# A change to a kernel

A Trainium2 kernel in Tile. Each change is traced through the code before it is run; then its result is given, and at the end why.

## The inputs

From the reference program:

~~~python
kernel_name = 'mk_seq_preln_d1_jaxref_r8_71c02e'
~~~

The reference program's inputs, by name, type and shape:

~~~text
L0_attn_x: float32 [2, 1024, 256]
L0_attn_q_kernel: float32 [256, 256]
L0_attn_k_kernel: float32 [256, 64]
L0_attn_v_kernel: float32 [256, 64]
L0_attn_out_kernel: float32 [256, 256]
L0_ffn_gate_w: float32 [60, 256]
L0_ffn_shared_gate_w: float32 [1, 256]
L0_ffn_w13: float32 [60, 352, 256]
L0_ffn_w2: float32 [60, 256, 176]
L0_ffn_se_gate_up_w: float32 [1408, 256]
L0_ffn_se_down_w: float32 [256, 704]
~~~

## The kernel

This version passes the check below. Parts that the changes do not touch are left out, as marked.

~~~python
from contextlib import ExitStack
import concourse.bass as bass
import concourse.tile as tile
from concourse import mybir
from concourse.masks import make_identity
from concourse._compat import with_exitstack
F32 = mybir.dt.float32
BF16 = mybir.dt.bfloat16
I32 = mybir.dt.int32
AF = mybir.ActivationFunctionType
ALU = mybir.AluOpType
AX = mybir.AxisListType
PSUM = bass.MemoryType.PSUM
P = 128
B, T, C = 2, 1024, 256
NT = B * T // P
TPB = T // P
NH, NKV, H = 16, 4, 16
G = NH // NKV
CC = C // P
QB = 512
NQ = T // QB
E, I = 60, 176
ISH = 704
NC2 = -(-ISH // P)
TOPK = 4
IB = I - P
W1C = 2 * P + 64 + IB
LN_EPS = 1e-5
RMS_EPS = 1e-6
FB = 512
RB = 4
SE = 8
CAPS = [208] * (SE + 6) + [176] * 10 + [160] * 8 + [144] * 6 + [128] * 22
CAP = max(CAPS)
SP = CAP // 2
ES = NT * P
OB = -(-(ES - min(CAPS)) // P)
SLT, TOK = C, C + TOPK
XA = 4
XR = C + 16
NEWTON = 3
LEAD = 2**18
NONE = 1e6
# ... lines 45 to 59 left out
):
# ... lines 61 to 63 left out
    def pool(name, bufs, side="left", space=None):
        kw = {"side": side} if space is None else {"space": space}
        s = ExitStack()
        return s.enter_context(tc.tile_pool(name=name, bufs=bufs, reuse_waits="tile", **kw)), s
    const = ctx.enter_context(tc.tile_pool(name="const", bufs=1, side="left"))
    small = ctx.enter_context(tc.tile_pool(name="small", bufs=4, side="left"))
    wpool = ctx.enter_context(tc.tile_pool(name="wpool", bufs=SE, side="left"))
    acc = const.tile([P, NT, C], F32, name="acc")
    ident = const.tile([P, P], F32, name="ident")
    wgate_sb = const.tile([P, CC, E + 1], F32, name="wgate_sb")
    dram = ctx.enter_context(tc.tile_pool(name="dram", bufs=1, space=bass.MemoryType.DRAM))
    xg = dram.tile([E * ES + 2 * P, XR], F32, name="xg")
    yt = dram.tile([TOPK * NT * P, C], F32, name="yt")
    def row_stats(src, mv, i):
        st = small.tile([P, nc.vector.BN_STATS_DIM], F32, tag="st", name=f"st{i}")
        nc.vector.bn_stats(st, src)
        nc.vector.bn_aggr(mv, st)
    def rsqrt_of(dst, var, eps, n):
        rows = eps if isinstance(eps, tuple) else (eps,)
        dims = [P, n] if len(rows) == 1 else [P, len(rows), n]
        v = small.tile(dims, F32, tag=f"rs_v{len(rows)}", name="rs_v")
        y = small.tile(dims, F32, tag=f"rs_y{len(rows)}", name="rs_y")
        t = small.tile(dims, F32, tag=f"rs_t{len(rows)}", name="rs_t")
        if len(rows) == 1:
            nc.vector.tensor_scalar_add(v, var, eps)
        else:
            for k, f in enumerate(rows):
                nc.vector.tensor_scalar_add(v[:, k, :], var[:, k, :], f)
        nc.vector.tensor_scalar(
            y.bitcast(I32), v.bitcast(I32), -0.5, 1597463007.0, ALU.mult, ALU.add
        )
        for k in range(NEWTON):
            nc.vector.tensor_mul(t, y, y)
            nc.vector.scalar_tensor_tensor(t, t, -0.5, v, ALU.mult, ALU.mult)
            nc.vector.scalar_tensor_tensor(
                dst if k == NEWTON - 1 else y, t, 1.5, y, ALU.add, ALU.mult
            )
    for a, b in ((0, 2), (2, 4), (4, 8), (8, NT)):
        nc.sync.dma_start(acc[:, a:b, :], xt[:, a:b, :])
    make_identity(nc, ident)
    ends_of, ends_s = pool("ends", 1, "right")
    att, att_s = pool("att", 1, "right")
    pj, pj_s = pool("pj", 2, "right")
    wqkv_sb = pj.tile([P, CC, NH * H + 2 * NKV * H], F32, name="wqkv_sb", bufs=1)
    nc.scalar.dma_start(wqkv_sb, wqkv.rearrange("(c p) n -> p c n", p=P))
    rope_sb = pj.tile([P, TPB, 2 * H], F32, name="rope_sb", bufs=1)
    nc.scalar.dma_start(rope_sb, rope)
    odd_sb = const.tile([P, 1], I32, name="odd_sb")
    nc.sync.dma_start(odd_sb, odd)
    wout_sb = ends_of.tile([P, G // 2, C], F32, name="wout_sb")
    nc.sync.dma_start(wout_sb, wout)
    nc.sync.dma_start(wgate_sb, wgate.rearrange("(c p) n -> p c n", p=P))
    tri_sb = const.tile([P, P], F32, name="tri_sb")
    nc.sync.dma_start(tri_sb, tri)
    qpad = [pj.tile([P, G, NKV, 32], F32, name=f"qpad{i}", bufs=1) for i in range(2)]
    kpad = [pj.tile([P, RB, NKV, 32], F32, name=f"kpad{i}", bufs=1) for i in range(2)]
    vaug = att.tile([P, NT, NKV, 3 * H], F32, name="vaug")
    for t in (kpad[0], qpad[0], qpad[1]):
        nc.gpsimd.memset(t, 0.0)
    nc.gpsimd.memset(vaug[:, :, :, H : 2 * H], 1.0)
    nc.gpsimd.memset(kpad[1], 0.0)
    void = pj.tile([SP, 2, XR], F32, name="void", bufs=1)
    nc.gpsimd.memset(void, 0.0)
    nc.gpsimd.memset(void[:, :, TOK : TOK + 1], NONE)
    for e in range(E):
        rows = xg[e * ES : e * ES + CAP, :].rearrange("(t p) c -> p t c", p=SP)
        nc.sync.dma_start(rows, void)
    ws = []
    for e in range(SE):
        ws.append(wpool.tile([P, CC * W1C + 2 * C], F32, tag="w", name=f"w{e}"))
        nc.sync.dma_start(ws[e], wexp[e])
    zero = pj.tile([P, 2, C], F32, name="zero", bufs=1)
    nc.gpsimd.memset(zero, 0.0)
    for i in range(TOPK * NT // 2):
        rows = yt[2 * i * P : 2 * (i + 1) * P, :].rearrange("(t p) c -> p t c", p=P)
        nc.sync.dma_start(rows, zero)
    base = const.tile([P, E], F32, name="base")
    slotid = const.tile([P, E, 2], F32, name="slotid")
    keyrow = const.tile([P, E], F32, name="keyrow")
    keycol = const.tile([E, 1], F32, name="keycol")
    down = const.tile([E, E], F32, name="down")
    expno = const.tile([E, P], F32, name="expno")
    slot1 = const.tile([P, 1], F32, name="slot1")
    rowno = const.tile([P, OB], F32, name="rowno")
    kplace = const.tile([P, TOPK], F32, name="kplace")
    tokno = const.tile([P, NT], F32, name="tokno")
    for t, pattern, first, by_row in (
        (base, [[ES, E]], 1, 0),
        (keyrow[:, 0:SE], [[-1, SE]], SE, 0),
# ... lines 153 to 158 left out
        (rowno, [[P, OB]], 0, 1),
        (kplace, [[NT * P, TOPK]], 0, 0),
        (tokno, [[P, NT]], 0, 1),
    ):
        nc.gpsimd.iota(
            t,
            pattern,
            base=first,
            channel_multiplier=by_row,
            allow_small_or_imprecise_dtypes=True,
        )
    for t in (keyrow[:, 0:SE], keycol[0:SE, :]):
        nc.gpsimd.tensor_scalar(t, t, LEAD, LEAD, ALU.mult, ALU.add)
    tri_b = const.tile([P, P], BF16, name="tri_b")
    nc.gpsimd.tensor_copy(tri_b, tri_sb)
    ones_b = const.tile([P, P], BF16, name="ones_b")
    nc.gpsimd.memset(ones_b, 1.0)
    ones_f = const.tile([E, P], F32, name="ones_f")
    nc.gpsimd.memset(ones_f, 1.0)
    pad = const.tile([P, RB, 8 - TOPK], F32, name="pad")
    for f in range(8 - TOPK):
        nc.gpsimd.memset(pad[:, :, f : f + 1], -1.0 - f)
    took = const.tile([P, NT, E], BF16, name="took")
    before = const.tile([P, NT + 1, E], BF16, name="before")
    nc.gpsimd.memset(before[:, 0, :], 0.0)
    mv2 = const.tile([P, NT, 2], F32, name="mv2")
    rstd2 = const.tile([P, NT], F32, name="rstd2")
    sg = const.tile([P, NT], F32, name="sg")
    wk = const.tile([P, NT, TOPK], F32, name="wk")
    cnt = const.tile([P, E], F32, name="cnt")
    nblk = const.tile([1, E + 1], I32, name="nblk")
    over = const.tile([P, E], F32, name="over")
    cap0 = const.tile([1, E], I32, name="cap0")
    start = const.tile([P, E], F32, name="start")
    byrank = const.tile([1, E], I32, name="byrank")
    mv = const.tile([P, NT, 2], F32, name="mv")
    rstd = const.tile([P, NT], F32, name="rstd")
    ss = const.tile([P, 2, NT], F32, name="ss")
    rqk = const.tile([P, 2, NT], F32, name="rqk")
    qk0, qk0_s = pool("qk0", 1, "left")
    qT = [(qk0, att)[b].tile([P, G, T], F32, name=f"qT{b}") for b in range(B)]
    kT = [(qk0, att)[b].tile([P, T], F32, name=f"kT{b}") for b in range(B)]
# ... lines 201 to 203 left out
    def bank(n, name):
        return ps_misc.tile([P, n], F32, tag="misc", name=name)
    def any_bank(n, name):
        return ps_sc.tile([P, 2 * QB], F32, tag="sc", name=name)[:, 0:n]
    def project(tiles, bank, first):
        copy = nc.scalar.copy if first else nc.vector.tensor_copy
        of = slice(tiles[0], tiles[-1] + 1)
        set_ = tiles[0] // RB
        b, c0 = tiles[0] // TPB, tiles[0] % TPB * P
        hh = H // 2
        turns = ((0, hh, H), (hh, 0, H + hh))
        for k, i in enumerate(tiles):
            row_stats(acc[:, i, :], mv[:, i, :], i)
            if k % 2 and not first:
                yield
        rsqrt_of(rstd[:, of], mv[:, of, 1], LN_EPS, RB)
        if not first:
            yield
        xn, xnT = {}, {}
        for k, i in enumerate(tiles):
            xn[i] = pj.tile([P, C], F32, tag="xn", bufs=RB, name=f"xn{i}")
            nc.vector.tensor_scalar(
                xn[i], acc[:, i, :], mv[:, i, 0:1], rstd[:, i : i + 1], ALU.subtract, ALU.mult
            )
        yield
        for k in range(0, RB, 2):
            tp = bank(2 * CC * P, f"xtp{tiles[k]}").rearrange("p (t c n) -> p t c n", t=2, c=CC)
            for t in range(2):
                for c in range(CC):
                    nc.tensor.transpose(
                        tp[:, t, c, :], xn[tiles[k + t]][:, c * P : (c + 1) * P], ident
                    )
            both = pj.tile([P, 2, CC, P], F32, tag="xnT", name=f"xnT{tiles[k]}")
            copy(both, tp)
            for t in range(2):
                xnT[tiles[k + t]] = both[:, t]
            yield
        rope_of = rope_sb[:, tiles[0] % TPB : tiles[0] % TPB + RB, :]
        u = pj.tile([P, RB, G + 1, NKV, H], F32, tag="u", name=f"u{set_}")
        t2 = pj.tile([P, RB, NH, H], F32, tag="t2", name=f"t2_{set_}")
        def heads(k):
            return u[:, k, 0:G].rearrange("p j g h -> p (j g) h")
        def cos(k, n):
            return rope_of[:, k, None, 0:H].to_broadcast([P, n, H])
        def turn(k):
            q1 = pj.tile([P, NH, H], F32, tag="q1", name=f"q1_{tiles[k]}")
            nc.vector.tensor_tensor(q1, heads(k), cos(k, NH), ALU.mult)
            nc.vector.tensor_add(t2[:, k], q1, t2[:, k])
        for k, i in enumerate(tiles):
            pq = bank(384, f"pq{i}")
            for c in range(CC):
                nc.tensor.matmul(
                    pq, lhsT=xnT[i][:, c, :], rhs=wqkv_sb[:, c, :], start=c == 0, stop=c == CC - 1
                )
            nc.vector.tensor_copy(u[:, k].rearrange("p j g h -> p (j g h)"), pq[:, 0:320])
            nc.vector.tensor_copy(
                vaug[:, i].rearrange("p g (w h) -> p g w h", w=3)[:, :, 0:3:2, :],
                pq[:, 320:384]
                .rearrange("p (g w h) -> p g w h", g=NKV, w=1)
                .to_broadcast([P, NKV, 2, H]),
            )
            for s, (part, f) in enumerate(
                ((u[:, k, 0:G], 1.0 / (NH * H)), (u[:, k, G], 0.25))
            ):
                sq = pj.tile([P, G, NKV, H], F32, tag="sq", bufs=1, name=f"sq{i}_{s}")
                sq = sq if s == 0 else sq[:, 0]
                if first:
                    nc.scalar.activation(
                        sq, part, AF.Square, scale=f**0.5, accum_out=ss[:, s, i : i + 1]
                    )
                else:
                    nc.vector.scalar_tensor_tensor(
                        sq, part, f, part, ALU.mult, ALU.mult, accum_out=ss[:, s, i : i + 1]
                    )
            for to, fr, s0 in turns:
                nc.gpsimd.tensor_tensor(
                    t2[:, k, :, to : to + hh],
                    heads(k)[:, :, fr : fr + hh],
                    rope_of[:, k, None, s0 : s0 + hh].to_broadcast([P, NH, hh]),
                    ALU.mult,
                )
            if first and k:
                turn(k - 1)
            yield
        k1 = pj.tile([P, RB, NKV, H], F32, tag="k1", bufs=1, name=f"k1_{set_}")
        k2 = pj.tile([P, RB, NKV, H], F32, tag="k2", bufs=1, name=f"k2_{set_}")
        nc.vector.tensor_tensor(
            k1, u[:, :, G], rope_of[:, :, None, 0:H].to_broadcast([P, RB, NKV, H]), ALU.mult
        )
        for to, fr, s0 in turns:
            nc.vector.tensor_tensor(
                k2[:, :, :, to : to + hh],
                u[:, :, G, :, fr : fr + hh],
                rope_of[:, :, None, s0 : s0 + hh].to_broadcast([P, RB, NKV, hh]),
                ALU.mult,
            )
        nc.vector.tensor_add(kpad[set_ % 2][:, :, :, 0:H], k1, k2)
        if first:
            turn(RB - 1)
        tp = bank(RB * P, f"ktp{set_}").rearrange("p (t n) -> p t n", t=RB)
        for k in range(RB):
            nc.tensor.transpose(
                tp[:, k, :], kpad[set_ % 2][:, k].rearrange("p g h -> p (g h)"), ident
            )
        copy(kT[b][:, c0 : c0 + RB * P], tp.rearrange("p t n -> p (t n)"))
        rsqrt_of(rqk[:, :, of], ss[:, :, of], (RMS_EPS, H * RMS_EPS), RB)
        yield
        def queries(k):
            i = tiles[k]
            rq = rqk[:, 0, i : i + 1]
            to = qpad[i % 2][:, :, :, 0:H].rearrange("p j g h -> p (j g) h")
            if first:
                nc.vector.tensor_scalar_mul(to, t2[:, k], rq)
                return
            q1 = pj.tile([P, NH, H], F32, tag="q1", name=f"q1_{i}")
            nc.vector.scalar_tensor_tensor(q1, heads(k), rq, cos(k, NH), ALU.mult, ALU.mult)
            nc.vector.scalar_tensor_tensor(to, t2[:, k], rq, q1, ALU.mult, ALU.add)
        queries(0)
        if not first:
            yield
        for k, i in enumerate(tiles):
            tp = bank(G * P, f"qtp{i}").rearrange("p (j n) -> p j n", j=G)
            for j in range(G):
                nc.tensor.transpose(
                    tp[:, j, :], qpad[i % 2][:, j].rearrange("p g h -> p (g h)"), ident
                )
            copy(qT[b][:, :, c0 + k * P : c0 + (k + 1) * P], tp)
            if k + 1 < RB:
                queries(k + 1)
                yield
    def scores(b, qb, jp, jj, s):
        t0, s0, j = qb * QB, s * P, 2 * jp + jj
        scs = []
        for half in range(2):
            sc = ps_sc.tile([P, 2, QB], F32, tag="sc", name="sc")
            scs.append(sc)
            for gg in range(2):
                r = 32 * (2 * half + gg)
                nc.tensor.matmul(
                    sc[:, gg, :],
                    lhsT=kT[b][r : r + 32, s0 : s0 + P],
                    rhs=qT[b][r : r + 32, j, t0 : t0 + QB],
                    start=True,
                    stop=True,
                )
        es = []
        i = b * TPB + s
        for sc in scs:
            ex = att.tile([P, 2, QB], F32, tag="ex", bufs=4, name="ex")
            nc.scalar.activation(ex, sc, AF.Exp, scale=rqk[:, 1, i : i + 1])
            es.append(ex)
        return es
    SWAP = [(m + H) % 32 for m in range(32)]
    slow = []
    later = []
    num = den = None
    def group_end(av, encT, jp, jj):
        nonlocal num, den
        if jj == 0:
            num = ends_of.tile([P, QB], F32, tag="num", bufs=2, name="num")
            den = ends_of.tile([P, QB], F32, tag="den", bufs=2, name="den")
            nc.vector.tensor_copy(num, av)
            slow.append(lambda d=den, n=num: nc.vector.stream_shuffle(d, n, SWAP))
            return
        while slow:
            slow.pop(0)()
        n, d = num, den
        den2 = ends_of.tile([P, QB], F32, tag="den2", bufs=1, name="den2")
        nc.vector.copy_predicated(n, odd_sb.to_broadcast([P, QB]), av)
        nc.vector.stream_shuffle(den2, av, SWAP)
        slow.append(lambda: nc.vector.copy_predicated(d, odd_sb.to_broadcast([P, QB]), den2))
        for c in range(0, QB, P):
            slow.append(lambda c=c: nc.vector.reciprocal(d[:, c : c + P], d[:, c : c + P]))
        slow.append(lambda: nc.vector.tensor_mul(encT[:, jp, :], n, d))
    def out_step(i, t, encT):
        def step():
            po = bank(2 * C, f"po{i}").rearrange("p (t c) -> p t c", t=2)
            for k in range(2):
                for jp in range(G // 2):
                    nc.tensor.matmul(
                        po[:, k, :],
                        lhsT=encT[:, jp, (t + k) * P : (t + k + 1) * P],
                        rhs=wout_sb[:, jp, :],
                        start=jp == 0,
                        stop=jp == G // 2 - 1,
                    )
            nc.vector.tensor_add(acc[:, i : i + 2, :], po, acc[:, i : i + 2, :])
        return step
    scatters = []
    def route(n, tiles, gap, copy, paced):
        nt = len(tiles)
        of_n = slice(tiles[0], tiles[-1] + 1)
        def rtile(tag, width):
            return rw.tile([P, RB, width], F32, tag=tag, name=f"{tag}{n}")[:, 0:nt, :]
        for k, i in enumerate(tiles):
            row_stats(acc[:, i, :], mv2[:, i, :], i)
            if k % 2:
                yield
        rsqrt_of(rstd2[:, of_n], mv2[:, of_n, 1], LN_EPS, nt)
        yield
        for i in tiles:
            nc.vector.tensor_scalar(
                xs[:, i, 0:C],
                acc[:, i, :],
                mv2[:, i, 0:1],
                rstd2[:, i : i + 1],
                ALU.subtract,
                ALU.mult,
            )
        nc.gpsimd.tensor_copy(xs[:, of_n, TOK], tokno[:, of_n])
        yield
        lg = rtile("lg", E + 1)
        for k in range(0, nt, 2):
            tp = bank(2 * CC * P, f"tp2_{tiles[k]}").rearrange("p (c t n) -> p c t n", c=CC, t=2)
            for t in range(2):
                for c in range(CC):
                    nc.tensor.transpose(
                        tp[:, c, t, :], xs[:, tiles[k + t], c * P : (c + 1) * P], ident
                    )
            copy(
                x2T[:, :, tiles[k] * P : (tiles[k] + 2) * P],
                tp.rearrange("p c t n -> p c (t n)"),
            )
            yield
        lp = bank(nt * 64, f"lg{n}").rearrange("p (t e) -> p t e", t=nt)
        for t, i in enumerate(tiles):
            for c in range(CC):
                nc.tensor.matmul(
                    lp[:, t, 0 : E + 1],
                    lhsT=x2T[:, c, i * P : (i + 1) * P],
# ... lines 434 to 438 left out
        nmx = small.tile([P, RB], F32, tag="nmx", name=f"nmx{n}")[:, 0:nt]
        nc.vector.tensor_reduce(nmx, lg[:, :, 0:E], AX.X, ALU.max)
        ex = rtile("rex", E)
        nc.vector.tensor_tensor(
            ex, lg[:, :, 0:E], nmx[:, :, None].to_broadcast([P, nt, E]), ALU.subtract
        )
        nc.scalar.activation(ex, ex, AF.Exp)
        nc.scalar.activation(sg[:, of_n], lg[:, :, E], AF.Exp, scale=-1.0)
        nc.vector.tensor_scalar_add(sg[:, of_n], sg[:, of_n], 1.0)
        nc.vector.reciprocal(sg[:, of_n], sg[:, of_n])
        yield
        sm = small.tile([P, RB], F32, tag="sm", name=f"sm{n}")[:, 0:nt]
# ... lines 451 to 471 left out
        for _ in range(gap):
# ... lines 473 to 496 left out
        def send(t, k, n):
            i = tiles[t]
            at_ = const.tile([P, n], I32, name=f"idx{i}_{k}")
# ... lines 500 to 521 left out
        def weigh(t, i):
            hit = rw.tile([P, E], F32, tag="hit", name=f"hit{n}")
            for k in range(TOPK):
                nc.vector.scalar_tensor_tensor(
                    hit,
                    slot[:, t, :],
                    at[:, t, k : k + 1],
                    cw[:, t, :],
                    ALU.is_equal,
                    ALU.mult,
                    accum_out=wk[:, i, k : k + 1],
                )
# ... lines 534 to 536 left out
    def count(bank):
# ... lines 538 to 553 left out
        ahead_of = rk.tile([E, E], F32, name="ahead_of")
        nc.vector.tensor_scalar(ahead_of, keyrow[0:E, :], keycol, 1.0, ALU.is_lt, ALU.mult)
        behind_it = rk.tile([E, 1], F32, name="behind_it")
        nc.vector.tensor_reduce(behind_it, ahead_of, AX.X, ALU.add)
        has = rk.tile([E, E], F32, name="has")
        nc.vector.tensor_scalar(has, down, behind_it, 1.0, ALU.is_equal, ALU.mult)
        key["ahead_of"], key["has"] = ahead_of, has
    def ranks(bank):
# ... lines 562 to 576 left out
        rank = rk.tile([P, E], F32, name="rank")
        nc.vector.tensor_copy(rank, who[:, E : 2 * E])
        caps = rk.tile([P, E], F32, name="caps")
        nc.vector.memset(caps, float(min(CAPS)))
        for r in range(1, E):
            if CAPS[r] < CAPS[r - 1]:
                step = rk.tile([P, E], F32, name=f"step{r}")
# ... lines 584 to 590 left out
        more = rk.tile([1, E, OB], F32, name="more_b")
# ... lines 592 to 597 left out
        blks = rk.tile([1, E + 1], F32, name="blks")
# ... lines 599 to 602 left out
    def shared(blocks, sw, ps_sg, ps_so):
        def ups(n, hs):
            for m in range(NC2):
                last = m == NC2 - 1
                ps = []
                for part in range(1 if last else 2):
                    p = ps_sg.tile([P, FB], F32, tag=f"sg{part}", name=f"sg{n}_{m}_{part}")
# ... lines 610 to 627 left out
        def downs(n, hs):
            for t in range(FB // P):
                i = n * (FB // P) + t
                po = ps_so.tile([P, C], F32, tag="so", name=f"so{i}")
# ... lines 632 to 646 left out
        for n in blocks:
            hs = sw.tile([P, NC2, FB], F32, tag="hs", name=f"hs{n}")
# ... lines 649 to 654 left out
    def up(xT, w, h, n, ps_gu, name):
        ab = ps_gu.tile([P, 2, P * 2], F32, tag="gua", name=f"gua{name}")
        ps = {"ga": ab[:, 0, :], "ua": ab[:, 1, :]}
        ps["gub"] = ps_gu.tile([P, P * 2], F32, tag="gub", name=f"gub{name}")
        for part, c0, m in (("ga", 0, P), ("ua", P, P), ("gub", 2 * P, 64 + IB)):
# ... lines 660 to 672 left out
    def send_back(y, at):
        s = nc.gpsimd.indirect_dma_start(
            out=yt[:, :],
            out_offset=bass.IndirectOffsetOnAxis(ap=at, axis=0),
            in_=y,
            in_offset=None,
            bounds_check=TOPK * NT * P - 1,
            oob_is_err=False,
        )
        if scattered:
            tc.declare_no_dep(s.ins, group="back", reason="rows of their own")
        tc.add_to_no_dep_group("back", s.ins)
        scattered.append(s)
    def place(dst, rows, me):
        n = rows.shape[0]
        k0 = small.tile([n, 1], F32, tag="k0", name="k0")
        hit = small.tile([n, TOPK], F32, tag="wh", name="wh")
        nc.vector.scalar_tensor_tensor(
            hit, rows[:, SLT : SLT + TOPK], me, kplace[0:n, :], ALU.is_equal, ALU.mult,
            accum_out=k0,
        )
        nc.vector.tensor_add(dst, k0, rows[:, TOK : TOK + 1])
    order = [
        (b, qb, jp, jj, s)
# ... lines 697 to 699 left out
        for jj in range(2)
        for s in range(TPB)
    ]
    with tc.manual_schedule(engines={mybir.EngineType.PE}), ExitStack() as both:
# ... lines 704 to 707 left out
        )
        def warm(n):
            to = bank(P, "warm")
            for _ in range(n):
                nc.tensor.matmul(to, lhsT=ident, rhs=ident, start=True, stop=True)
        warm(24)
        early = project(range(RB), any_bank, True)
        late = project(range(RB, TPB), bank, False)
        for _ in range(3):
            next(early)
        for _ in range(2):
            next(late)
        for _ in range(RB):
            next(early)
        warm(8)
        next(early)
        warm(12)
        for _ in early:
            pass
        R = len(order)
        RQ = R // (B * NQ)
        behind = [(0, late)]
        for k in (2, 3):
            behind.append((0, project(range(k * RB, (k + 1) * RB), bank, False)))
        ends = []
        def fill(r):
            if ends and ends[0][0] <= r:
                ends.pop(0)[1]()
                return
            while behind and behind[0][0] <= r:
                try:
                    next(behind[0][1])
                    return
                except StopIteration:
                    behind.pop(0)
        encT = av = None
        ahead = scores(*order[0])
        for _ in range(2):
            next(late)
        for r, (b, qb, jp, jj, s) in enumerate(order):
            if r == R // B:
                for _, steps in behind:
                    assert next(steps, R) == R
                behind.clear()
                pj_s.close()
                qk0_s.close()
                fc, fc_s = pool("fc", 1, "left")
                xs = fc.tile([P, NT, XR], F32, name="xs")
                nc.gpsimd.memset(xs[:, :, C:XR], 0.0)
                x2T = fc.tile([P, CC, NT * P], F32, name="x2T")
                ws1_sb = fc.tile([P, CC, 2 * ISH], F32, name="ws1_sb")
                nc.sync.dma_start(ws1_sb, ws1.rearrange("(c p) n -> p c n", p=P))
                ws2_sb = fc.tile([P, NC2, C], F32, name="ws2_sb")
                nc.sync.dma_start(ws2_sb, ws2.rearrange("(c p) n -> p c n", p=P))
                rw, rw_s = pool("rw", 2, "left")
                for n in range(B * NQ - 1):
                    tiles = range(n * RB, (n + 1) * RB)
                    behind.append(
                        ((n + 1) * RQ + 8, route(n, tiles, 3, nc.vector.tensor_copy, True))
# ... lines 767 to 770 left out
            fill(r)
            if jp == 0 and jj == 0 and s == 0:
                encT = ends_of.tile(
                    [P, G // 2, QB], F32, tag="encT", bufs=1, name=f"encT{b}_{qb}"
                )
            if s == 0:
                av = ps_av.tile([P, QB], F32, tag="av", name=f"av{b}_{qb}_{jp}_{jj}")
            for g in range(NKV):
                nc.tensor.matmul(
                    av[32 * g : 32 * g + 32, :],
                    lhsT=vaug[:, b * TPB + s, g, H * jj : H * jj + 32],
                    rhs=es[g // 2][:, g % 2, :],
                    start=s == 0,
                    stop=s == TPB - 1,
                )
            for _ in range((1, 1, 2)[r] if r < 3 else 0):
                fill(r)
            if s == TPB - 1:
                group_end(av, encT, jp, jj)
                if jp == 1 and jj == 1:
                    for t in range(0, QB // P, 2):
                        i = (b * T + qb * QB) // P + t
                        ends.append((r + (9 if r + 1 < R else 5), out_step(i, t, encT)))
            elif slow:
                slow.pop(0)()
            if later:
# ... lines 797 to 805 left out
        ps_m2, ps_m2_s = pool("ps_m2", 1, space=PSUM)
        turns = [0]
        def bank(n, name):
            turns[0] += 1
            of = (ps_misc, ps_m2)[turns[0] % 2]
            return of.tile([P, n], F32, tag="misc", name=name)
        sw, sw_s = pool("sw", 2, "left")
        ps_sg, ps_sg_s = pool("ps_sg", 2, space=PSUM)
        ps_so, ps_so_s = pool("ps_so", 2, space=PSUM)
        h = RB // 2
        rest = [
            route(NT // RB - 1 + k, range(NT - RB + k * h, NT - RB + (k + 1) * h), 3, nc.scalar.copy, False)
            for k in range(2)
        ]
        for _, steps in behind:
            for _ in steps:
                pass
        blocks = range(NT * P // FB)
        half = len(blocks) // 2
        went = 0
        for r, _ in enumerate(shared(blocks[:half], sw, ps_sg, ps_so)):
            for _ in range(2 if r >= 3 else 1):
                if ends:
                    fill(R + r)
                elif r >= 5:
                    next(rest[went % 2], None)
                    went += 1
# ... lines 833 to 841 left out
        hbuf = [eh.tile([P, 2, CAP], F32, name=f"hbuf{i}") for i in range(3)]
# ... lines 843 to 849 left out
        def tile_of(cap):
            return (cap // 2, 2) if cap > P else (cap, 1)
        def rows_of(r, no):
            rows, n = tile_of(CAPS[r])
            xe = ew.tile([P, 2, XR], F32, tag="xe", bufs=XA + 3, name=f"xe{r}")[0:rows, 0:n, :]
            nc.sync.dma_start(
                xe, xg[bass.ds(no * ES, CAPS[r]), :].rearrange("(t p) c -> p t c", p=rows)
            )
            return xe
        def weights_of(no, r):
            w = wpool.tile([P, CC * W1C + 2 * C], F32, tag="w", name=f"w{r}")
            nc.sync.dma_start(w, wexp[bass.ds(no, 1)].rearrange("o p c -> p (o c)"))
            return w
        def expert_at(r):
            if r < SE:
                return r
            return nc.values_load(
                byrank[0:1, r : r + 1],
                engines=(mybir.EngineType.SP,),
                min_val=0,
                max_val=E - 1,
            )
        def turned(r, xe):
            rows, n = tile_of(CAPS[r])
            tp = ps_x.tile([P, CC, CAP], F32, tag="tpe", name=f"tpe{r}")[:, :, 0 : CAPS[r]]
# ... lines 875 to 881 left out
            xT = ew.tile([P, CC, CAP], F32, tag="xT", name=f"xT{r}")[:, :, 0 : CAPS[r]]
            nc.vector.tensor_copy(xT, tp)
            return xT
        def second(r, w, h, xe):
            rows, n = tile_of(CAPS[r])
            dst = ew.tile([P, 2], I32, tag="dst", name=f"dst{r}")[0:rows, :]
            for t in range(n):
                place(dst[:, t : t + 1], xe[:, t, :], slotid[0:rows, r, t : t + 1])
            po = ps_y.tile([P, 2, C], F32, tag="ye", name=f"ye{r}")[0:rows, 0:n, :]
            ys = ew.tile([P, 2, C], F32, tag="ys", name=f"ys{r}")[0:rows, 0:n, :]
# ... lines 892 to 912 left out
        ):
            def spare(n, name):
                return ps_x.tile([P, 2 * CAP], F32, tag="tpe", name=name)[:, 0:n]
            nos = {}
            xes = {}
            def bring(k):
                r = turn_of[k]
                if r not in nos:
                    nos[r] = expert_at(r)
                ws.append(weights_of(nos[r], r))
# ... lines 923 to 948 left out
    def over_block(e, j, c0, w):
        r0 = nc.snap(e * ES + c0 + j * P)
        xo = ew.tile([P, XR], F32, tag="xo", bufs=1, name="xo")
        nc.sync.dma_start(xo, xg[bass.ds(r0, P), :])
        ok = small.tile([P, 1], I32, tag="ok", name="ok")
        nc.vector.tensor_tensor(ok, rowno[:, bass.ds(j, 1)], over[:, bass.ds(e, 1)], ALU.is_lt)
        xz = ew.tile([P, XR], F32, tag="xz", bufs=1, name="xz")
# ... lines 956 to 958 left out
        me = small.tile([P, 1], F32, tag="me", name="me")
        nc.vector.tensor_add(me, rowno[:, bass.ds(j, 1)], start[:, bass.ds(e, 1)])
        dst = ew.tile([P, 1], I32, tag="dst", name="dst_o")
        place(dst, xz, me)
        tp = ps_x.tile([P, CC, P], F32, tag="tpe", name="tpe_o")
        for c in range(CC):
            nc.tensor.transpose(tp[:, c, :], xz[:, c * P : (c + 1) * P], ident)
        xT = ew.tile([P, CC, P], F32, tag="xT", name="xT_o")
# ... lines 967 to 969 left out
        po = ps_y.tile([P, C], F32, tag="ye", name="ye_o")
# ... lines 971 to 978 left out
        ys = ew.tile([P, C], F32, tag="ys", name="ys_o")
# ... lines 980 to 982 left out
    with tc.If(most > 0):
        with tc.For_i(0, E) as e:
            n_e = nc.values_load(nblk[0:1, bass.ds(e, 1)], min_val=0, max_val=OB)
            with tc.If(n_e > 0):
                w = wpool.tile([P, CC * W1C + 2 * C], F32, tag="w", name="w_o")
# ... lines 988 to 999 left out
    def gather(i):
        got = gw.tile([P, TOPK, C], F32, tag="got", name=f"got{i}")
        rows = yt.rearrange("(k n p) c -> n p k c", k=TOPK, p=P)
        nc.sync.dma_start(got, rows[i])
        for k in range(TOPK):
            nc.vector.scalar_tensor_tensor(
                acc[:, i, :], got[:, k, :], wk[:, i, k : k + 1], acc[:, i, :], ALU.mult, ALU.add
            )
    with tc.manual_schedule(engines={mybir.EngineType.PE, mybir.EngineType.DVE}):
        todo = list(range(NT))
        for r, _ in enumerate(shared(blocks[half:], sw, ps_sg, ps_so)):
# ... lines 1011 to 1063 left out
def kernel(**inputs):
# ... lines 1065 to 1069 left out
    for name, a in _laid_out(inputs).items():
        a = np.ascontiguousarray(a)
        arrays[f"in_{name}_dram"] = a
        args.append(
            nc.dram_tensor(
# ... lines 1075 to 1077 left out
    args.append(nc.dram_tensor("out_0_dram", (B, T, C), F32, kind="ExternalOutput").ap())
# ... lines 1079 to 1083 left out
~~~

## The check

Each version is built for the chip and then run in the instruction-level simulator with its race detector on. The run must end, and the outputs must be finite and agree with the reference within bounds. A version can fail by a data race, a semaphore race, a deadlock, NaN or inf, wrong values, a read of memory that it has not written, or a refusal by the build. The simulator fills memory that was never written with NaN and refuses most reads of bytes that still belong to an earlier tile. Tile gives a tile its slot at its first write; tiles of one tag take their slots in the order in which the code first writes them, while other ready work may be reordered; a deadlock over slots is found when the kernel is built.

## Change 1, to the kernel above

~~~diff
--- before.py
+++ after.py
@@ -78,17 +78,11 @@
         st = small.tile([P, nc.vector.BN_STATS_DIM], F32, tag="st", name=f"st{i}")
         nc.vector.bn_stats(st, src)
         nc.vector.bn_aggr(mv, st)
-    def rsqrt_of(dst, var, eps, n):
-        rows = eps if isinstance(eps, tuple) else (eps,)
-        dims = [P, n] if len(rows) == 1 else [P, len(rows), n]
-        v = small.tile(dims, F32, tag=f"rs_v{len(rows)}", name="rs_v")
-        y = small.tile(dims, F32, tag=f"rs_y{len(rows)}", name="rs_y")
-        t = small.tile(dims, F32, tag=f"rs_t{len(rows)}", name="rs_t")
-        if len(rows) == 1:
-            nc.vector.tensor_scalar_add(v, var, eps)
-        else:
-            for k, f in enumerate(rows):
-                nc.vector.tensor_scalar_add(v[:, k, :], var[:, k, :], f)
+    def rsqrt_of(dst, v):
+        dims = list(v.shape)
+        kind = "".join(str(n) for n in dims[1:])
+        y = small.tile(dims, F32, tag=f"rs_y{kind}", name="rs_y")
+        t = small.tile(dims, F32, tag=f"rs_t{kind}", name="rs_t")
         nc.vector.tensor_scalar(
             y.bitcast(I32), v.bitcast(I32), -0.5, 1597463007.0, ALU.mult, ALU.add
         )
@@ -192,6 +186,7 @@
     start = const.tile([P, E], F32, name="start")
     byrank = const.tile([1, E], I32, name="byrank")
     mv = const.tile([P, NT, 2], F32, name="mv")
+    var = const.tile([P, NT], F32, name="var")
     rstd = const.tile([P, NT], F32, name="rstd")
     ss = const.tile([P, 2, NT], F32, name="ss")
     rqk = const.tile([P, 2, NT], F32, name="rqk")
@@ -212,20 +207,18 @@
         b, c0 = tiles[0] // TPB, tiles[0] % TPB * P
         hh = H // 2
         turns = ((0, hh, H), (hh, 0, H + hh))
+        rope_of = rope_sb[:, tiles[0] % TPB : tiles[0] % TPB + RB, :]
+        xn, xnT = {}, {}
         for k, i in enumerate(tiles):
             row_stats(acc[:, i, :], mv[:, i, :], i)
-            if k % 2 and not first:
+            xn[i] = pj.tile([P, C], F32, tag="xn", bufs=RB + 2, name=f"xn{i}")
+            nc.vector.tensor_scalar_sub(xn[i], acc[:, i, :], mv[:, i, 0:1])
+            if set_ == 1 or k % 2 and not first:
                 yield
-        rsqrt_of(rstd[:, of], mv[:, of, 1], LN_EPS, RB)
-        if not first:
-            yield
-        xn, xnT = {}, {}
-        for k, i in enumerate(tiles):
-            xn[i] = pj.tile([P, C], F32, tag="xn", bufs=RB, name=f"xn{i}")
-            nc.vector.tensor_scalar(
-                xn[i], acc[:, i, :], mv[:, i, 0:1], rstd[:, i : i + 1], ALU.subtract, ALU.mult
-            )
-        yield
+        nc.vector.tensor_scalar_add(var[:, of], mv[:, of, 1], LN_EPS)
+        rsqrt_of(rstd[:, of], var[:, of])
+        if set_ != 1:
+            yield
         for k in range(0, RB, 2):
             tp = bank(2 * CC * P, f"xtp{tiles[k]}").rearrange("p (t c n) -> p t c n", t=2, c=CC)
             for t in range(2):
@@ -237,83 +230,163 @@
             copy(both, tp)
             for t in range(2):
                 xnT[tiles[k + t]] = both[:, t]
-            yield
-        rope_of = rope_sb[:, tiles[0] % TPB : tiles[0] % TPB + RB, :]
-        u = pj.tile([P, RB, G + 1, NKV, H], F32, tag="u", name=f"u{set_}")
+            if first and k == 0:
+                yield
+            elif not first:
+                yield
+        def norm(*which):
+            v = small.tile([P, 2, RB], F32, tag="ms", name=f"ms{set_}_{which[0]}")
+            for s in which:
+                nc.vector.scalar_tensor_tensor(
+                    v[:, s], var[:, of], (RMS_EPS, H * RMS_EPS)[s], ss[:, s, of], ALU.mult, ALU.add
+                )
+            a, b_ = which[0], which[-1] + 1
+            rsqrt_of(rqk[:, a:b_, of], v[:, a:b_])
+        pk = bank(RB * 2 * NKV * H, f"pk{set_}").rearrange("p (t w n) -> p t w n", t=RB, w=2)
+        pqs = {}
+        def project_to(to, i, c0, n):
+            for c in range(CC):
+                nc.tensor.matmul(
+                    to,
+                    lhsT=xnT[i][:, c, :],
+                    rhs=wqkv_sb[:, c, c0 : c0 + n],
+                    start=c == 0,
+                    stop=c == CC - 1,
+                )
+        def queries_of(k):
+            pqs[k] = bank(2 * NH * H, f"pq{tiles[k]}").rearrange("p (t n) -> p t n", t=2)
+            for t in range(2):
+                project_to(pqs[k][:, t], tiles[k + t], 0, NH * H)
+        for k, i in enumerate(tiles):
+            project_to(pk[:, k].rearrange("p w n -> p (w n)"), i, NH * H, 2 * NKV * H)
+        if first:
+            for k in range(0, RB, 2):
+                queries_of(k)
+        uk = pj.tile([P, RB, NKV, H], F32, tag="uk", bufs=1, name=f"uk{set_}")
+        k1 = pj.tile([P, RB, NKV, H], F32, tag="k1", bufs=1, name=f"k1_{set_}")
+        k2 = pj.tile([P, RB, NKV, H], F32, tag="k2", bufs=1, name=f"k2_{set_}")
+        nc.vector.tensor_copy(uk.rearrange("p t g h -> p t (g h)"), pk[:, :, 0, :])
+        def square_keys():
+            sq = pj.tile([P, RB, NKV * H], F32, tag="sqk", bufs=1, name=f"sqk{set_}")
+            of_k = uk.rearrange("p t g h -> p t (g h)")
+            nc.vector.scalar_tensor_tensor(sq, of_k, 1.0 / NKV, of_k, ALU.mult, ALU.mult)
+            nc.vector.tensor_reduce(ss[:, 1, of], sq, AX.X, ALU.add)
+        def turn_keys():
+            nc.vector.tensor_tensor(
+                k1, uk, rope_of[:, :, None, 0:H].to_broadcast([P, RB, NKV, H]), ALU.mult
+            )
+            for to, fr, s0 in turns:
+                nc.vector.tensor_tensor(
+                    k2[:, :, :, to : to + hh],
+                    uk[:, :, :, fr : fr + hh],
+                    rope_of[:, :, None, s0 : s0 + hh].to_broadcast([P, RB, NKV, hh]),
+                    ALU.mult,
+                )
+            nc.vector.tensor_add(kpad[set_ % 2][:, :, :, 0:H], k1, k2)
+        def values():
+            for k, i in enumerate(tiles):
+                to = vaug[:, i].rearrange("p g (w h) -> p g w h", w=3)[:, :, 0:3:2, :]
+                fr = (
+                    pk[:, k, 1]
+                    .rearrange("p (g w h) -> p g w h", g=NKV, w=1)
+                    .to_broadcast([P, NKV, 2, H])
+                )
+                if first:
+                    nc.scalar.activation(to, fr, AF.Copy, scale=rstd[:, i : i + 1])
+                else:
+                    nc.vector.tensor_scalar_mul(to, fr, rstd[:, i : i + 1])
+        def keys():
+            tp = bank(RB * P, f"ktp{set_}").rearrange("p (t n) -> p t n", t=RB)
+            for k in range(RB):
+                nc.tensor.transpose(
+                    tp[:, k, :], kpad[set_ % 2][:, k].rearrange("p g h -> p (g h)"), ident
+                )
+            copy(kT[b][:, c0 : c0 + RB * P], tp.rearrange("p t n -> p (t n)"))
+        if first:
+            square_keys()
+            turn_keys()
+        elif b == 0:
+            turn_keys()
+            values()
+            yield
+            keys()
+            square_keys()
+            norm(1)
+            yield
+        else:
+            square_keys()
+            values()
+            yield
+            norm(1)
+            yield
+            nc.vector.tensor_tensor(
+                uk.rearrange("p t g h -> p t (g h)"),
+                uk.rearrange("p t g h -> p t (g h)"),
+                rqk[:, 1, of, None].to_broadcast([P, RB, NKV * H]),
+                ALU.mult,
+            )
+            turn_keys()
+            yield
+            keys()
+            yield
+        u = pj.tile([P, RB, G, NKV, H], F32, tag="u", name=f"u{set_}")
         t2 = pj.tile([P, RB, NH, H], F32, tag="t2", name=f"t2_{set_}")
         def heads(k):
-            return u[:, k, 0:G].rearrange("p j g h -> p (j g) h")
+            return u[:, k].rearrange("p j g h -> p (j g) h")
         def cos(k, n):
             return rope_of[:, k, None, 0:H].to_broadcast([P, n, H])
+        def take(k):
+            copy(
+                u[:, k : k + 2].rearrange("p t j g h -> p t (j g h)"),
+                pqs[k],
+            )
+            for i in (k, k + 1):
+                sq = pj.tile([P, G, NKV, H], F32, tag="sq", bufs=1, name=f"sq{tiles[i]}")
+                ms = ss[:, 0, tiles[i] : tiles[i] + 1]
+                f = 1.0 / (NH * H)
+                if first:
+                    nc.scalar.activation(sq, u[:, i], AF.Square, scale=f**0.5, accum_out=ms)
+                else:
+                    nc.vector.scalar_tensor_tensor(
+                        sq, u[:, i], f, u[:, i], ALU.mult, ALU.mult, accum_out=ms
+                    )
+                for to, fr, s0 in turns:
+                    nc.gpsimd.tensor_tensor(
+                        t2[:, i, :, to : to + hh],
+                        heads(i)[:, :, fr : fr + hh],
+                        rope_of[:, i, None, s0 : s0 + hh].to_broadcast([P, NH, hh]),
+                        ALU.mult,
+                    )
         def turn(k):
             q1 = pj.tile([P, NH, H], F32, tag="q1", name=f"q1_{tiles[k]}")
             nc.vector.tensor_tensor(q1, heads(k), cos(k, NH), ALU.mult)
             nc.vector.tensor_add(t2[:, k], q1, t2[:, k])
-        for k, i in enumerate(tiles):
-            pq = bank(384, f"pq{i}")
-            for c in range(CC):
-                nc.tensor.matmul(
-                    pq, lhsT=xnT[i][:, c, :], rhs=wqkv_sb[:, c, :], start=c == 0, stop=c == CC - 1
-                )
-            nc.vector.tensor_copy(u[:, k].rearrange("p j g h -> p (j g h)"), pq[:, 0:320])
-            nc.vector.tensor_copy(
-                vaug[:, i].rearrange("p g (w h) -> p g w h", w=3)[:, :, 0:3:2, :],
-                pq[:, 320:384]
-                .rearrange("p (g w h) -> p g w h", g=NKV, w=1)
-                .to_broadcast([P, NKV, 2, H]),
-            )
-            for s, (part, f) in enumerate(
-                ((u[:, k, 0:G], 1.0 / (NH * H)), (u[:, k, G], 0.25))
-            ):
-                sq = pj.tile([P, G, NKV, H], F32, tag="sq", bufs=1, name=f"sq{i}_{s}")
-                sq = sq if s == 0 else sq[:, 0]
-                if first:
-                    nc.scalar.activation(
-                        sq, part, AF.Square, scale=f**0.5, accum_out=ss[:, s, i : i + 1]
-                    )
-                else:
-                    nc.vector.scalar_tensor_tensor(
-                        sq, part, f, part, ALU.mult, ALU.mult, accum_out=ss[:, s, i : i + 1]
-                    )
-            for to, fr, s0 in turns:
-                nc.gpsimd.tensor_tensor(
-                    t2[:, k, :, to : to + hh],
-                    heads(k)[:, :, fr : fr + hh],
-                    rope_of[:, k, None, s0 : s0 + hh].to_broadcast([P, NH, hh]),
-                    ALU.mult,
-                )
-            if first and k:
-                turn(k - 1)
-            yield
-        k1 = pj.tile([P, RB, NKV, H], F32, tag="k1", bufs=1, name=f"k1_{set_}")
-        k2 = pj.tile([P, RB, NKV, H], F32, tag="k2", bufs=1, name=f"k2_{set_}")
-        nc.vector.tensor_tensor(
-            k1, u[:, :, G], rope_of[:, :, None, 0:H].to_broadcast([P, RB, NKV, H]), ALU.mult
-        )
-        for to, fr, s0 in turns:
-            nc.vector.tensor_tensor(
-                k2[:, :, :, to : to + hh],
-                u[:, :, G, :, fr : fr + hh],
-                rope_of[:, :, None, s0 : s0 + hh].to_broadcast([P, RB, NKV, hh]),
-                ALU.mult,
-            )
-        nc.vector.tensor_add(kpad[set_ % 2][:, :, :, 0:H], k1, k2)
         if first:
-            turn(RB - 1)
-        tp = bank(RB * P, f"ktp{set_}").rearrange("p (t n) -> p t n", t=RB)
-        for k in range(RB):
-            nc.tensor.transpose(
-                tp[:, k, :], kpad[set_ % 2][:, k].rearrange("p g h -> p (g h)"), ident
-            )
-        copy(kT[b][:, c0 : c0 + RB * P], tp.rearrange("p t n -> p (t n)"))
-        rsqrt_of(rqk[:, :, of], ss[:, :, of], (RMS_EPS, H * RMS_EPS), RB)
-        yield
+            for k in range(0, RB, 2):
+                take(k)
+            keys()
+            values()
+            yield
+            turn(0)
+            turn(1)
+            norm(0, 1)
+        else:
+            for k in range(0, RB, 2):
+                queries_of(k)
+                take(k)
+                yield
+            norm(0)
+            yield
         def queries(k):
             i = tiles[k]
             rq = rqk[:, 0, i : i + 1]
             to = qpad[i % 2][:, :, :, 0:H].rearrange("p j g h -> p (j g) h")
+            if first and k < 2:
+                nc.vector.tensor_scalar_mul(to, t2[:, k], rq)
+                return
             if first:
-                nc.vector.tensor_scalar_mul(to, t2[:, k], rq)
+                turn(k)
+                nc.scalar.activation(to, t2[:, k], AF.Copy, scale=rq)
                 return
             q1 = pj.tile([P, NH, H], F32, tag="q1", name=f"q1_{i}")
             nc.vector.scalar_tensor_tensor(q1, heads(k), rq, cos(k, NH), ALU.mult, ALU.mult)
@@ -327,8 +400,10 @@
                 nc.tensor.transpose(
                     tp[:, j, :], qpad[i % 2][:, j].rearrange("p g h -> p (g h)"), ident
                 )
+            if first and k + 1 < RB:
+                queries(k + 1)
             copy(qT[b][:, :, c0 + k * P : c0 + (k + 1) * P], tp)
-            if k + 1 < RB:
+            if not first and k + 1 < RB:
                 queries(k + 1)
                 yield
     def scores(b, qb, jp, jj, s):
@@ -350,7 +425,7 @@
         i = b * TPB + s
         for sc in scs:
             ex = att.tile([P, 2, QB], F32, tag="ex", bufs=4, name="ex")
-            nc.scalar.activation(ex, sc, AF.Exp, scale=rqk[:, 1, i : i + 1])
+            nc.scalar.activation(ex, sc, AF.Exp, scale=rqk[:, 1, i : i + 1] if b == 0 else 1.0)
             es.append(ex)
         return es
     SWAP = [(m + H) % 32 for m in range(32)]
@@ -399,7 +474,9 @@
             row_stats(acc[:, i, :], mv2[:, i, :], i)
             if k % 2:
                 yield
-        rsqrt_of(rstd2[:, of_n], mv2[:, of_n, 1], LN_EPS, nt)
+        v = small.tile([P, nt], F32, tag="var2", name=f"var2_{n}")
+        nc.vector.tensor_scalar_add(v, mv2[:, of_n, 1], LN_EPS)
+        rsqrt_of(rstd2[:, of_n], v)
         yield
         for i in tiles:
             nc.vector.tensor_scalar(
@@ -710,17 +787,14 @@
             to = bank(P, "warm")
             for _ in range(n):
                 nc.tensor.matmul(to, lhsT=ident, rhs=ident, start=True, stop=True)
-        warm(24)
+        warm(11)
         early = project(range(RB), any_bank, True)
         late = project(range(RB, TPB), bank, False)
-        for _ in range(3):
-            next(early)
-        for _ in range(2):
-            next(late)
-        for _ in range(RB):
-            next(early)
-        warm(8)
         next(early)
+        next(early)
+        warm(7)
+        next(early)
+        next(late)
         warm(12)
         for _ in early:
             pass
@@ -742,7 +816,7 @@
                     behind.pop(0)
         encT = av = None
         ahead = scores(*order[0])
-        for _ in range(2):
+        for _ in range(RB - 1):
             next(late)
         for r, (b, qb, jp, jj, s) in enumerate(order):
             if r == R // B:
@@ -768,7 +842,8 @@
             es = ahead
             if r + 1 < R:
                 ahead = scores(*order[r + 1])
-            fill(r)
+            if r != 2:
+                fill(r)
             if jp == 0 and jj == 0 and s == 0:
                 encT = ends_of.tile(
                     [P, G // 2, QB], F32, tag="encT", bufs=1, name=f"encT{b}_{qb}"
@@ -783,7 +858,7 @@
                     start=s == 0,
                     stop=s == TPB - 1,
                 )
-            for _ in range((1, 1, 2)[r] if r < 3 else 0):
+            if r in (0, 2):
                 fill(r)
             if s == TPB - 1:
                 group_end(av, encT, jp, jj)
~~~

### Trace

1. Hunks in order.
- `rsqrt_of(dst, v)`: takes a value with eps already added; the `small` tags become `rs_y{kind}`/`rs_t{kind}`, and the `rs_v` tags go.
- New const `var` [128,16].
- `project`, front: `xn` holds x minus mean only; tag `xn` has `bufs=RB + 2`; the yields move; set 1 yields on each tile.
- `project`, middle: `norm`; `pk`, one bank for the keys and values of four tiles; `pqs`, two tiles of queries per bank; new tags `uk`, `sqk`, `ms`; `u` loses its key part; `values`, `keys`, `take`.
- `project`, tail: `turn` for tiles 2 and 3 moves into `queries`, with an ACT `Copy`.
- `scores`: the Exp scale is 1.0 for b = 1.
- `route`: tag `var2`.
- Driver: warm counts, `next` counts, and fills at r = 0 and r = 2.

2. Algebra. `xn` no longer carries rstd, so a projected row is the old row divided by rstd. For RMS, rstd·k/sqrt(rstd²·ms + eps) equals k/sqrt(ms + eps·(var+LN_EPS)). `norm` forms `var*eps + ss` with `var` already holding LN_EPS, which is the same number. For keys, `1.0 / NKV` is the old 0.25, paired with H·RMS_EPS as before. Values need rstd back, and `values()` multiplies by `rstd[:, i : i + 1]` on both paths. The scale factors agree.

3. For b = 1 the Exp scale is dropped. Is the key norm applied elsewhere? Sets 2 and 3 run `square_keys`, `norm(1)`, then multiply `uk` by `rqk[:, 1, of, None]`, then `turn_keys` and `keys`. The rotation is linear, so scaling before it equals scaling the score. Squares are taken before the in-place multiply. Sets 0 and 1 take `b == 0` and do not pre-scale, so each key is scaled exactly once.

4. Early generator, set 0. There is no yield in the statistics loop; E1 follows rsqrt, E2 the first transpose pair. The third `next` runs pair two, `pk`, both `pq`, the key work, `take`, `keys`, `values`, and stops at E3. The drain then does `turn(0)`, `turn(1)`, `norm(0, 1)` and the queries. `norm` reads `ss[:, 0]` (from `take`'s `accum_out`) and `ss[:, 1]` (from `square_keys`), both earlier. `for _ in early` ends before `scores(*order[0])`, so qT and kT columns 0–511, rqk 0–3 and vaug 0–3 have been written.

5. Late generator, set 1. Do its keys come before the first use? Yields: four in the statistics loop (Y1–Y4), none after rsqrt, Y5 and Y6 after transpose pairs, Y7 after `turn_keys`/`values`, Y8 after `keys`/`square_keys`/`norm(1)`, Y9 and Y10 after `take`, Y11 after `norm(0)`, Y12 after `queries(0)`, Y13–Y15 in the transposes. The driver spends one `next` in the prelude and `RB - 1` = 3 after the first scores, reaching Y4. At r = 0, two fills reach Y6. At r = 1, one reaches Y7. At r = 2 the first fill is skipped and the one after the av matmuls reaches Y8.

6. First consumers. r = 2 issues scores for s = 3, which is set 0. r = 3 issues scores for s = 4, reading kT columns 512–639 and `rqk[:, 1, 4]`, both written on the way to Y8 one trip before. The av matmul at r = 4 reads vaug tile 4, written on the way to Y7. The margin is one fill and it holds. Queries of set 1 end at r = 10; qb = 1 is first asked for at r = 31.

7. Sets 2 and 3 have 16 yields each: 2 statistics, 1 rsqrt, 2 transposes, 4 in the key branch, 2 takes, 1 `norm(0)`, 1 after `queries(0)`, 3 in the tail. The fill that meets StopIteration at r = 10 goes straight on to set 2, which ends at r = 26; set 3 starts there and, losing about two fills to `ends` at r = 40, finishes near r = 44. The first b = 1 scores are issued at r = 63, and the assertion at r = 64 finds nothing left.

8. Bank shapes. `pk` is 4·2·64 = 512 fp32, 2048 bytes, one bank; `pq` is 2·256 = 512, the same. Columns 256–383 of `wqkv_sb` are keys then values, matching the old 256:320 and 320:384. Four accumulation groups share `pk`. The Trainium skill's PSUM page says a first matmul clears written-bits over the bank but keeps data; each group runs c = 0, 1 to its end before the next starts, so no partial sum is overwritten.

9. Can the bank tags deadlock, with PE in program order? For `misc`, taken at the tightest as one slot: `pk`'s readers (`uk` copy, `values`) are emitted before `ktp` on both non-first paths; each `pq` is read by `take(k)` before the next; each `xtp` is copied in its own step. No yield leaves a bank with an unwritten reader.

10. The first set uses tag `sc`, and there `keys()` comes before `values()`. Suppose `ktp` must wait for `pk`'s slot. The release needs `values()` on ACT, which reads `pk` and `rstd`, never `ktp`. But `pk` holds one slot only, and the copies of `pq0` and `pq2` in `take`, emitted before `keys()`, free another for `ktp`, so `ktp` need not wait for `values()`. `pq2` waiting for `pq0` needs `take(0)`, which depends only on `pq0`. No cycle closes, whatever the left-out buffer count from two up.

11. SBUF slots. `xn`: tiles 0–3, then 4 in the prelude, fit six; tile 6 reuses slot 0, whose transposes were issued earlier. `xnT` has two slots, both live until `queries_of(2)`; the next set starts after. `uk`, `sqk`, `k1`, `k2` with one slot are read within their set. `qpad[i % 2]`: the first path writes the other pad before the copy, and its transposes are already issued.

12. Is `ms` read where unwritten? `norm(1)` writes `v[:, 1]` and reads `v[:, 1:2]`; `norm(0)` reads `v[:, 0:1]`. No NaN half is touched. Kinds "24", "14", "4", "2" differ, so each `rs` tag has one shape. `var` and `rstd` are written just before E1, and on the way to Y5, before every reader.

13. Rotary for queries. GpSimd writes all of `t2[:, i]` from SBUF operands only. The first path turns tiles 0 and 1 before `queries`, and 2 and 3 inside it, once each. The other path never calls `turn` and adds `q1` in `queries`. No tile is turned twice.

14. Operand legality. `AF.Copy` with a [128,1] scale on ACT reads PSUM or SBUF; the ScalarE page allows a per-partition scale operand. `tensor_scalar_mul` has one PSUM tensor input; its scalar is SBUF. `bitcast` now meets a slice with an unchanged element size, which keeps the pattern. Space: `u` −2048, `uk` +1024, `sqk` +1024, `xn` +2048, plus about 600 in `const` and `small`; growth near 2.6 KiB, against an attention-phase sum of the printed tiles near 195 KiB of 208.

15. Weighing. No step leaves a fault. The riskiest new access is scores at s = 4 reading kT and rqk of set 1, one trip after they are written; `if r in (0, 2):` closes it. Remaining doubt is builder acceptance of the sliced bitcast and the per-partition-scaled Copy. The forecast is a pass.

Verdict before the run: it passes the check (chance of passing: 88 in 100).

### Result

The version passed the check.

## Why change 1 passed

A near version read memory that it had not written, or went out of bounds:

~~~text
RuntimeError: Attempt to read data for sbuf tensor rqk_273 (id: 59) accessed memory that's uninitialized
~~~

From that version to this one:

~~~diff
--- before.py
+++ after.py
@@ -312,5 +312,4 @@
             keys()
             square_keys()
-            yield
             norm(1)
             yield
~~~

The tightest place is the first use of set 1's key norm. In trip r = 3, `ahead = scores(*order[r + 1])` issues key tile s = 4 before `fill(r)`, and its Exp reads `rqk[:, 1, i : i + 1]` with i = 4. `norm(1)` must therefore have been emitted by the end of trip 2.

The driver resumes `late` once in the prelude and three times in `for _ in range(RB - 1):`. It then resumes it twice in trip 0, once in trip 1 and once in trip 2, eight resumptions in all. The eighth starts after `values()` and runs `keys()`, `square_keys()` and `norm(1)` to the next yield. The write of `rqk` columns 4 to 7 therefore comes one trip ahead of the read, because those three calls share one step.

The near version had a `yield` between `square_keys()` and `norm(1)`. Its eighth resumption stopped there, so `norm(1)` waited for `fill(r)` in trip 3, after that trip's scores. Its message names `rqk_273` as uninitialized, which fits. The column is likely 4, since the message gives none. The rule comes from the check and the code: a read emitted ahead of its only write has no write to wait for, and the simulator refuses most reads of unwritten bytes.

The trace in hindsight. The forecast was right. Steps 5 and 6 decided it: they counted the yields to Y8 and placed the set 1 reads one trip later. The near version's failure on `rqk` confirms that a margin of one fill is real.

Step 14 is false in "near 195 KiB of 208": the printed tiles live in the attention phase come to about 201 KiB before `small`, and about 203 KiB with it. The sum still fits. Step 1 is wrong on the fills: the count at r = 0 stays at two, while r = 1 goes from two to one and r = 2 from three to one. Step 11 is wrong that both `xnT` slots are live until `queries_of(2)`: that call reads only the second pair, and the first pair is last read by `queries_of(0)`. Neither slip changes the forecast.

Step 10 rested on a buffer count of at least two, which is set in left-out lines, and step 6's r = 31 on a loop order partly left out. The result settles the open doubts about the sliced bitcast, the Copy with a per-partition scale, the bank order and the space in the build and simulator. It settles nothing about a chip.

To carry over. When a change moves yields in a generator that a driver resumes by count, count the resumptions up to each write and compare them with the trip that first emits a read of those bytes, including each small statistic such as the key norm.
